# A change to a kernel

A Trainium2 kernel in raw Bass. Each change is traced through the code before it is run; then its result is given, and at the end why.

## The inputs

From the reference program:

~~~python
kernel_name = 'mk_flamingo_gated_d2_seqx_r8_6d8ba3'
~~~

The reference program's inputs, by name, type and shape:

~~~text
x: float32 [16, 128, 128]
ctx_1024: float32 [16, 77, 128]
g_xattn: float32 [2]
g_ffn: float32 [2]
L0_xattn_Wq: float32 [128, 128]
L0_xattn_bq: float32 [128]
L0_xattn_Wk: float32 [128, 128]
L0_xattn_bk: float32 [128]
L0_xattn_Wv: float32 [128, 128]
L0_xattn_bv: float32 [128]
L0_xattn_Wo: float32 [128, 128]
L0_xattn_bo: float32 [128]
L0_ffn_norm1_w: float32 [128]
L0_ffn_norm2_w: float32 [128]
L0_ffn_wq: float32 [128, 128]
L0_ffn_wk: float32 [128, 128]
L0_ffn_wv: float32 [128, 128]
L0_ffn_wo: float32 [128, 128]
L0_ffn_router_w: float32 [128, 8]
L0_ffn_sh_gate: float32 [128, 256]
L0_ffn_sh_up: float32 [128, 256]
L0_ffn_sh_down: float32 [256, 128]
L0_ffn_e_gate: float32 [8, 128, 256]
L0_ffn_e_up: float32 [8, 128, 256]
L0_ffn_e_down: float32 [8, 256, 128]
L1_xattn_w_sim: float32 [384]
L1_xattn_b_sim: float32 [1]
L1_xattn_W_qv: float32 [512, 128]
L1_xattn_b_qv: float32 [128]
L1_ffn_Wg: float32 [16, 128]
L1_ffn_We_gate: float32 [16, 64, 128]
L1_ffn_We_up: float32 [16, 64, 128]
L1_ffn_We_down: float32 [16, 128, 64]
L1_ffn_Ws_gate: float32 [256, 128]
L1_ffn_Ws_up: float32 [256, 128]
L1_ffn_Ws_down: float32 [128, 256]
L1_ffn_Wsg: float32 [1, 128]
~~~

## The kernel

This version passes the check below. Parts that the changes do not touch are left out, as marked.

~~~python
from contextlib import ExitStack
import concourse.bass as bass
from concourse import mybir
F32 = mybir.dt.float32
BF16 = mybir.dt.bfloat16
F32R = mybir.dt.float32r
I32 = mybir.dt.int32
U32 = mybir.dt.uint32
ALU = mybir.AluOpType
ACT = mybir.ActivationFunctionType
AX = mybir.AxisListType
P = 128
B = 16
D = 128
H = 16
DH = D // H
# ... lines 17 to 19 left out
G = 4
GB = B // G
GT = GB * P
# ... lines 23 to 29 left out
VZ_W = HB * (P + DH)
NQS, NKS, NKT, NVZ = 4, 3, 3, 4
# ... lines 32 to 41 stand in the diff
    TURNS = [(0, 4), (4, 8), (8, 10)]
    TURN_AT = [(0, 4), (0, 14), (0, 15), (0, 16), (0, 17), (1, 0), (1, 1), (1, 2), (1, 3), (1, 5)]
    RB = ((4, 5, 7, 5), (5, 5, 5, 5))
# ... lines 45 to 50 stand in the diff
        def sem(name):
            return ctx.enter_context(nc.semaphore(name))
        PS = ctx.enter_context(nc.psum_tensor("PS", [P, 8, 512], F32))
# ... lines 54 to 60 left out
        identf = sb("identf", [P, P])
        identb = sb("identb", [P, P], BF16)
# ... lines 63 to 71 left out
        wqv = sb("wqv", [P, 4, D])
# ... lines 73 to 76 left out
        W0H = [sb(f"W0H_{k}", [P, NC0 + 2, P], F32R) for k in KINDS]
        W0L = [sb(f"W0L_{k}", [P, NC0 + 2, P], F32R) for k in KINDS]
# ... lines 79 to 91 left out
        iota_i = sb("iota_i", [P, E1], I32)
        iota_e = sb("iota_e", [P, E1])
# ... lines 94 to 103 stand in the diff
        BCOL = sb("BCOL", [P, GB])
# ... lines 105 to 109 left out
        with ExitStack() as early:
# ... lines 111 to 140 left out
                        for t in (QT, QM))
# ... lines 142 to 148 stand in the diff
        SG, HH = work[2:4], work[4:6]
        HHI = [sb(f"HHI{u}", [P, GT], F32R) for u in range(LAG)]
        HLO = [sb(f"HLO{u}", [P, GT], F32R) for u in range(LAG)]
        YT = sb("YT", [P, GT])
        spare = [raw[k][:, c:c + GB, :].rearrange("p c d -> p (c d)") for k, c in ((0, NC1 + 2), (0, NC1 + 6), (1, NC1 + 2), (1, NC1 + 6))]
# ... lines 154 to 162 left out
        def stage(name, **by):
            made = {}
            for eng, names in by.items():
                for n in names.split():
# ... lines 167 to 182 stand in the diff
                                            "t32", "v", "k_sb", "max", "m", "rden", "ct", "z", "zs", "xn", "split_k", "split_q")}
        r_sem = [stage(f"r{m}", pe="t lg ct", act="h ht ct_sb", dve="e1 e2 cs" + " lg_sb top root" * (m == 0),
# ... lines 185 to 191 stand in the diff
        ln_chain, m_ln = sem("ln_chain"), sem("m_ln")
        block = ctx.enter_context(nc.Block())
# ... lines 194 to 201 stand in the diff
            n0, n1 = NCH
            def pick(*parts):
                return {c: [f for steps, lo, hi in parts if lo + c < hi for f in steps.get(lo + c, ())] for c in range(n0)}
# ... lines 205 to 217 left out
        def routed(p):
            return slice(0, GB) if p == 0 else slice(GB, B)
# ... lines 220 to 236 left out
        def _(sp):
            def tokens(g):
                sp.dma_start(X[:, g * GB:(g + 1) * GB, :], a["x"][g * GB:(g + 1) * GB].rearrange("b s d -> s b d")).then_inc(x_in[g], 16)
# ... lines 240 to 245 stand in the diff
            tokens(0)
# ... lines 247 to 250 left out
            sp.dma_start(gates[:, 0:2], row(a["g_xattn"], P)).then_inc(gates_in, 16)
            sp.dma_start(gates[:, 2:4], row(a["g_ffn"], P)).then_inc(gates_in, 16)
            sp.dma_start(bo_r[:], row(a["L0_xattn_bo"], P)).then_inc(gates_in, 16)
# ... lines 254 to 270 left out
            for k, n in enumerate(KINDS):
                r = raw[k % 2]
                if k == 2:
                    sp.wait_ge(halved, 1)
                if n == "down":
                    sp.dma_start(r[:, 0:NC0, :], a["L0_ffn_e_down"].rearrange("e (c f) d -> f (e c) d", c=F0 // P)).then_inc(raw_in[k], 16)
                    sp.dma_start(r[:, NC0:NC0 + 2, :], a["L0_ffn_sh_down"].rearrange("(c f) d -> f c d", f=P)).then_inc(raw_in[k], 16)
                else:
                    sp.dma_start(r[:, 0:NC0, :].rearrange("d (e f) c -> d e (f c)", e=E0),
                                 a["L0_ffn_e_" + n].rearrange("e d f -> d e f")).then_inc(raw_in[k], 16)
# ... lines 281 to 301 stand in the diff
                sp.wait_ge(m_sem["x"], 2 * G + 1 + k)
                at = slice(B - GB + 2 * k, B - GB + 2 * k + 2)
                sp.dma_start(out[at].rearrange("b s d -> s b d"), X[:, at, :]).then_inc(out_done, 16)
            sp.wait_ge(out_done, 16 * (G + 1))
        @block.gpsimd
        def _(pool):
# ... lines 308 to 310 left out
            def step(ins):
                n[0] += 1
                ins.then_inc(pool_c, 1)
                pool.wait_ge(pool_c, n[0])
            step(pool.memset(identf[:], 0.0))
            step(pool.affine_select(out=identf[:], in_=identf[:], compare_op=ALU.not_equal, fill=1.0, base=0,
                                    pattern=[[-1, P]], channel_multiplier=1))
            step(pool.memset(hmask[:], 1.0))
            step(pool.affine_select(out=hmask[:], in_=hmask[:], compare_op=ALU.is_ge, fill=0.0, base=0,
                                    pattern=[[-DH, H]], channel_multiplier=1))
            pool.affine_select(out=hmask[:], in_=hmask[:], compare_op=ALU.is_ge, fill=0.0, base=DH - 1,
                               pattern=[[DH, H]], channel_multiplier=-1).then_inc(consts, 1)
# ... lines 323 to 390 left out
            bias_group(2)
# ... lines 392 to 417 stand in the diff
            def normalised(b):
                k, i = b // HALF, b % HALF
                pool.tensor_scalar(Z[:, b, :], X[:, b, :], rs2[:, k, 0, i:i + 1], nmr[:, b:b + 1], ALU.mult, ALU.add).then_inc(b_sem["xn"], 1)
            def split_keys(b):
# ... lines 422 to 425 left out
                pool.tensor_tensor(S[:, :, 0:8], k, S[:, :, 8:16], ALU.subtract).then_inc(b_sem["split_k"], 1)
            def split_queries(b):
                q, S = T32[b % 2][:, 0, :].rearrange("p (h d) -> p h d", h=H), QS[b % NQS]
                pool.wait_ge(b_sem["hq"], b + 1)
                step(pool.tensor_tensor(q, q, S[:, :, 0:8], ALU.subtract))
                pool.memset(S[:, :, 48:50], 0.0)
                step(pool.tensor_copy(S[:, :, 32:48].rearrange("p h (c d) -> p h c d", c=2), q.unsqueeze(2).broadcast_to([P, H, 2, DH])))
# ... lines 433 to 441 stand in the diff
                        pool.wait_ge(raw_in[k], 32)
                    step(pool.tensor_copy(W0H[k][:, at, :], raw[k % 2][:, at, :]))
                    ins = pool.tensor_tensor(W0L[k][:, at, :], raw[k % 2][:, at, :], W0H[k][:, at, :].bitcast(F32), ALU.subtract)
# ... lines 445 to 454 left out
                    halves_of_weights(of(0))
# ... lines 456 to 462 stand in the diff
            batches(slot, 1, 2)
# ... lines 464 to 467 left out
            def token_scales(lo, n):
                at = slice(lo, lo + n)
                st, a_, b_, c_ = stats[:, at, :], p_a[:, 0:n], p_b[:, 0:n], p_c[:, 0:n]
# ... lines 471 to 484 left out
                pool.tensor_tensor(H2L[:, at], HT[m][side(m, g)][:], H2H[:, at].bitcast(F32), ALU.subtract).then_inc(r_sem[m]["low"], 1)
# ... lines 486 to 491 left out
                    pool.sem_inc(m_sem["yx"], 1)
# ... lines 493 to 499 left out
            def chunks(m, g, inserts):
                n = NCH[m]
                base = g * n + OFF[m][0]
# ... lines 503 to 509 left out
                pool.wait_ge(m_sem["hi"], base + k + 2)
                if not (start and k < LAG):
                    pool.wait_ge(m_sem["down"], base + k - (LAG - 1) + 1)
                t = turn_of(m, g, k)
                pool.tensor_tensor(HLO[t][:], HH[k % 2][:], HHI[t][:].bitcast(F32), ALU.subtract).then_inc(m_sem["lo"], 1)
# ... lines 515 to 549 left out
        def _(act):
# ... lines 551 to 606 left out
                act.wait_ge(b_sem["st"], 4 * b + j + 1)
# ... lines 608 to 623 left out
                    act.wait_ge(b_sem["st"], 4 * (b - 2) + 4)
                act.activation(QM[b % 2][:].rearrange("p c s -> p (c s)"), PS[:, 6, :].bitcast(BF16), ACT.Copy).then_inc(b_sem["qm_sb"], 1)
            def high(dst, b, i, signal):
# ... lines 627 to 638 left out
            def turned_tokens(m, g):
                R = r_sem[m]
                act.wait_ge(R["t"], g + 2)
                if m == 1:
                    act.wait_ge(R["lg"], g + 1)
                    act.wait_ge(R["low"], g + 1)
                elif g >= 2:
                    act.wait_ge(R["lg"], g)
                    act.wait_ge(R["low"], g)
                elif g == 1:
                    act.wait_ge(halved, 2)
                bank = RB[m][g if m == 0 else 0]
                scale = {"scale": n2w[:]} if m == 0 else {}
                act.activation(HT[m][side(m, g)][:], PS[:, bank, :], ACT.Copy, **scale).then_inc(R["ht"], 1)
                act.activation(H2H[:, bass.ds(g * GT, GT)], PS[:, bank, :], ACT.Copy, **scale).then_inc(R["ht"], 1)
            def scaled_tokens(g):
                if g == 0:
                    act.wait_ge(r_sem[0]["root"], 2)
                else:
                    act.wait_ge(r_sem[0]["scale"], 3 if g == G - 1 else 2)
                if g >= 2:
                    act.wait_ge(r_sem[0]["t"], g)
                for j in range(GB):
                    b = g * GB + j
                    ins = act.activation(HG[0][g % 2][:, j, :], Z[:, b, :], ACT.Copy, scale=rstd[:, b:b + 1])
                ins.then_inc(r_sem[0]["h"], 1)
            def tangents(p):
                act.wait_ge(r_sem[0]["e1"], 2 * p + 2)
                act.activation(PR[:, routed(p), :], PR[:, routed(p), :], ACT.Tanh, scale=0.5).then_inc(r_sem[0]["e1"], 1)
# ... lines 668 to 676 stand in the diff
                    exp(of(0), 1)
# ... lines 678 to 716 left out
            def chunks(m, g, inserts):
                n, per = NCH[m], MOE[m]["per"]
                base = g * n + OFF[m][0]
# ... lines 720 to 750 left out
            def matching(g):
# ... lines 752 to 777 left out
                def at_sb():
                    act.wait_ge(c_sem["at"], g + 2)
                    act.activation(AMT, PS[0:TC, 7, :], ACT.Copy).then_inc(c_sem["at_sb"], 1)
                def hq_sb():
                    act.wait_ge(c_sem["hq"], g + 2)
                    act.activation(HQ, PS[:, 7, :], ACT.Copy).then_inc(c_sem["hq_sb"], 1)
                def rtanh():
                    act.wait_ge(r_sem[1]["e1"], g * 2 + 2)
# ... lines 786 to 800 stand in the diff
            act.wait_ge(S["down"], every - LAG + 1)
            act.activation(HHI[(every - 1) % LAG][:], HH[1][:], ACT.Copy).then_inc(S["hi"], 1)
            act.wait_ge(S["down"], every + 1)
            act.wait_ge(S["yn"], 2 * G)
            for k in range(2):
                act.activation(YT[:, k * 2 * P:(k + 1) * 2 * P], PS[:, 6, k * 2 * P:(k + 1) * 2 * P], ACT.Copy).then_inc(S["yt"], 1)
        @block.vector
        def _(dve):
            class Chain:
                def __init__(self, s, per):
                    self.s, self.per, self.k, self.base = s, per, 0, 0
                def begin(self, i):
                    self.base, self.k = i * self.per, 0
                def __call__(self, ins, behind=0):
                    self.k += 1
                    ins.then_inc(self.s, 1)
                    if self.k > behind:
                        dve.wait_ge(self.s, self.base + self.k - behind)
                def end(self):
                    assert self.k == self.per, (self.k, self.per)
# ... lines 821 to 890 left out
                ins.then_inc(a_sem["st"], 1)
                dve.wait_ge(a_sem["st"], g + 1)
# ... lines 893 to 941 left out
                    dve.wait_ge(b_sem["st"], 4 * (b - NKT) + 4)
# ... lines 943 to 949 left out
                dve.tensor_tensor(CT[b % 2][:], PS[:, 7, 0:P], RDT[b % 2][:], ALU.mult).then_inc(b_sem["ct"], 1)
# ... lines 951 to 956 left out
            R0 = r_sem[0]
            ROOT = rstd[:, 0:GB]
            def mean_squares():
                ta, tb, st = t_a[:, 0:GB], t_b[:, 0:GB], stats[:, 0:GB, :]
# ... lines 961 to 965 left out
            def first_root():
                ta, tb, st = t_a[:, 0:GB], t_b[:, 0:GB], stats[:, 0:GB, :]
# ... lines 968 to 970 left out
            def better_root():
                ta, tb = t_a[:, 0:GB], t_b[:, 0:GB]
# ... lines 973 to 979 stand in the diff
                dve.tensor_copy(LG[:, at, 0:E0], PS[:, RB[0][g], 0:GB * E0].rearrange("p (b e) -> p b e", b=GB)).then_inc(R0["lg_sb"], 1)
                dve.wait_ge(R0["lg_sb"], g + 2)
                for b in range(g * GB, (g + 1) * GB):
                    ins = dve.max(top[:, b, :], LG[:, b, 0:E0])
                ins.then_inc(R0["top"], 1)
            def less_largest(p):
                at = routed(p)
                dve.wait_ge(R0["top"], 2 if p == 0 else G + 1)
                dve.tensor_tensor(PR[:, at, 0:E0], LG[:, at, 0:E0], top[:, at, 0:1].broadcast_to([P, at.stop - at.start, E0]), ALU.subtract)
                dve.tensor_tensor(PR[:, at, E0], top[:, at, 1], top[:, at, 0], ALU.subtract).then_inc(R0["e1"], 1)
# ... lines 990 to 993 left out
            def places(p, lo, hi):
                at = routed(p)
                nb = at.stop - at.start
# ... lines 997 to 1009 left out
            def difference_summed(p):
# ... lines 1011 to 1015 left out
                dve.scalar_tensor_tensor(out=wsel[:, at, 1], in0=PR[:, at, E0], scalar=-1.0, in1=t, op0=ALU.add, op1=ALU.mult).then_inc(R0["e2"], 1)
            def weights_in_place(p):
                at = routed(p)
                nb = at.stop - at.start
                w0, w1, cm, ct = wsel[:, at, 0], wsel[:, at, 1], comb[:, at, 0:E0], combt[:, at, 0:E0]
                dve.wait_ge(R0["e2"], 2 * p + 3)
                C0(dve.tensor_scalar(w0, w1, -0.5, 0.5, ALU.mult, ALU.add))
# ... lines 1023 to 1042 stand in the diff
                    row_maximum(of(3), 0)
                    row_maximum(of(3), 1)
# ... lines 1045 to 1047 left out
                    row_maximum(of(3), 2)
                if of(5) is not None:
# ... lines 1050 to 1057 stand in the diff
                    turned_keys(of(4))
                if of(3) is not None:
# ... lines 1060 to 1097 left out
            def logits_of(m, C, nb):
                EW = (E0, E1 + 1)[m]
# ... lines 1100 to 1103 left out
                C(ins)
            def two_largest(m, C, nb):
                take_wait()
                for b in range(nb):
# ... lines 1108 to 1125 stand in the diff
            def weights_of_two(g, C):
                w0, w1, sg = wsel[:, 0:GB, 0], wsel[:, 0:GB, 1], comb[:, 0:GB, E1]
                dve.wait_ge(r_sem[1]["e1"], g * 2 + 3)
# ... lines 1129 to 1148 stand in the diff
                base = g * n + OFF[m][0]
# ... lines 1150 to 1160 stand in the diff
                    dve.tensor_tensor(HH[c % 2][:], PS[:, 2 + c % 2, :], SG[c % 2][:], ALU.mult).then_inc(S["hid"], 1)
# ... lines 1162 to 1169 left out
            def residual(m, g):
# ... lines 1171 to 1179 left out
                if of_first:
# ... lines 1181 to 1184 left out
                    ins.then_inc(S["st"], 1)
            def turn(t):
                def go():
                    dve.wait_ge(turn_hi, t + 1)
                    c0, c1 = TURNS[t % 3]
                    dve.tensor_tensor(W1L[t // 3][:, c0:c1, :], PS[:, turn_bank(t), 0:(c1 - c0) * P].rearrange("p (c f) -> p c f", f=P),
# ... lines 1191 to 1197 stand in the diff
                    dve.wait_ge(c_sem["x"], i + 1)
# ... lines 1199 to 1222 left out
                    dve.tensor_copy(BCOL[:], PS[:, 5, P:P + GB]).then_inc(c_sem["bc"], 1)
                def product():
                    dve.wait_ge(c_sem["hq_sb"], g + 2)
                    dve.tensor_tensor(XH[:], PS[:, 7, :], XGT[:], ALU.mult).then_inc(c_sem["xh"], 1)
# ... lines 1227 to 1245 left out
                def route_a():
# ... lines 1247 to 1251 left out
                steps = [(5, norm), (s[0], mx), (s[1], bmax), (s[2], soft), (s[3], bcol), (s[4], product),
                         (s[5], weights), (s[6], update)]
# ... lines 1254 to 1267 stand in the diff
            dve.wait_ge(S["lo"], last + 1)
            t = last % LAG
            dve.tensor_tensor(HLO[t][:], HH[1][:], HHI[t][:].bitcast(F32), ALU.subtract).then_inc(S["lo"], 1)
            for k in range(2):
                dve.wait_ge(S["yn"], 2 * G + 1 + k)
# ... lines 1273 to 1276 left out
        def _(pe):
# ... lines 1278 to 1417 left out
                ins.then_inc(b_sem["st"], 1)
# ... lines 1419 to 1466 left out
                pe.wait_ge(b_sem["ct"], b + 1)
                pe.matmul(PS[:, 7, 360:488], CT[b % 2][:], wo[:], start=True, stop=True).then_inc(b_sem["wo"], 1)
            def logits(m, g):
                R, EW, w = r_sem[m], (E0, E1 + 1)[m], (wr0, wr1)[m]
# ... lines 1471 to 1475 left out
            def turn_tokens(m, g):
                R = r_sem[m]
                pe.wait_ge(R["h"], g + 2)
                if m == 1:
                    pe.wait_ge(R["ht"], g * 2 + 1)
                elif g == 2:
                    pe.wait_ge(b_sem["z"], B)
                elif g == 3:
                    pe.wait_ge(R["lg_sb"], 3)
# ... lines 1485 to 1496 stand in the diff
            def split_product(bank, high, low, x_high, x_low, start=True, stop=True):
                pe.matmul(PS[:, bank, :], high, x_high, start=start, stop=False)
                pe.matmul(PS[:, bank, :], high, x_low, start=False, stop=False)
                return pe.matmul(PS[:, bank, :], low, x_high, start=False, stop=stop)
            def first_gate(c):
# ... lines 1502 to 1512 stand in the diff
                if of(1) is not None:
                    scores_t(of(1), 2)
                if of(1) == B - 1:
                    scores_t(of(1), 3)
# ... lines 1517 to 1523 stand in the diff
                if of(1) == B - 1:
                    first_gate(1)
                elif of(1) is not None:
# ... lines 1527 to 1560 left out
                    turn_input(of(6))
# ... lines 1562 to 1568 stand in the diff
            pe.wait_ge(a_sem["v2_sb"], G)
# ... lines 1570 to 1594 left out
            def down(m, g, base, k, q):
                pe.wait_ge(S["lo"], base + k + 2)
# ... lines 1597 to 1603 stand in the diff
                pe.wait_ge(S["x"], q)
                if not isinstance(q, int):
                    pe.wait_ge(c_sem["xh"], q)
                elif q > 1:
                    pe.wait_ge(c_sem["xh"], {4: 3, 5: 3}.get(q, G) + 1)
# ... lines 1609 to 1613 left out
            def chunks(m, g, inserts):
                n, per = NCH[m], MOE[m]["per"]
                base = g * n + OFF[m][0]
                start = isinstance(g, int) and m == 0 and g == 0
                q = g + m * G
                xh, xl = H2H[:, bass.ds(g * GT, GT)], H2L[:, bass.ds(g * GT, GT)]
                before = 0 if m == 1 and isinstance(g, int) and g == 0 else m
                if m == 1:
                    pe.wait_ge(r_sem[1]["low"], g + 2)
# ... lines 1623 to 1644 stand in the diff
                        down(before, g - 1, base - NCH[before], NCH[before] + c - LAG, q)
# ... lines 1646 to 1649 left out
            def turn(t):
                def go():
                    bank = turn_bank(t)
                    if t == 9:
                        pe.wait_ge(turn_lo, 9)
# ... lines 1655 to 1661 stand in the diff
                        pe.wait_ge(turn_lo, t)
                    c0, c1 = TURNS[t % 3]
                    for c in range(c0, c1):
                        ins = pe.transpose(PS[:, bank, (c - c0) * P:(c - c0 + 1) * P], raw[(t // 3 + 1) % 2][:, c, :], identf[:])
                    ins.then_inc(turn_ps, 1)
                return go
            def matching(g):
# ... lines 1669 to 1689 left out
                    ins.then_inc(c_sem["at"], 1)
                def bbts():
                    pe.wait_ge(c_sem["bb"], g + 2)
                    pe.wait_ge(r_sem[1]["ct_sb"], g + 1)
# ... lines 1694 to 1701 left out
                    pe.wait_ge(c_sem["bc"], g + 2)
# ... lines 1703 to 1705 left out
                def outs():
                    pe.wait_ge(c_sem["xh"], g + 2)
                    pe.wait_ge(c_sem["wb"], g + 2)
                    for j in range(GB):
# ... lines 1710 to 1712 left out
                        ins = pe.matmul(o, XH[:, j * P:(j + 1) * P], wqv[:, 2, :], start=False, stop=True)
                    ins.then_inc(c_sem["o"], 1)
                def ct():
                    pe.wait_ge(r_sem[1]["cs"], g + 2)
# ... lines 1717 to 1732 stand in the diff
                down(1, G - 1, last_base, k, 2 * G - 1)
            pe.wait_ge(S["x"], 2 * G)
            for k in range(2):
                pe.wait_ge(S["yt"], 2 * G + 1 + k)
                for j in range(2):
                    ins = pe.transpose(PS[:, (7, 5)[k], j * P:(j + 1) * P], YT[:, (2 * k + j) * P:(2 * k + j + 1) * P], identf[:])
                ins.then_inc(S["yn"], 1)
# ... lines 1740 to 1759 left out
~~~

## The check

Each version is built for the chip and then run in the instruction-level simulator with its race detector on. The run must end, and the outputs must be finite and agree with the reference within bounds. A version can fail by a data race, a semaphore race, a deadlock, NaN or inf, wrong values, a read of memory that it has not written, or a refusal by the build. The simulator fills memory that was never written with NaN and refuses most reads of bytes that still belong to an earlier tile. The race detector takes semaphore waits and drains, with what follows from them, as order. Queue order serves between TensorE's matmuls and transposes, except in the row-tile case below; on another engine it does not order a compute instruction's write after an earlier compute instruction's read, whatever the distance. It also counts as data races, when nothing orders them, two engines on one PSUM bank and 32-partition quadrant, reads included; two matmuls from different row tiles of one tiling mode into one bank and quadrant; and two Pool instructions in which different Q7 cores both read or both write the same 16 partitions, the cores being counted from each operand's start partition. A wait on an engine's compute instruction covers its earlier compute instructions. Most reads of SBUF or PSUM bytes last written under another tensor's name are refused, padding included.

## Change 1, to the kernel above

~~~diff
--- before.py
+++ after.py
@@ -32,10 +32,9 @@
 E0, F0 = 8, 256
 E1, F1 = 16, 64
 KINDS = ("gate", "up", "down")
-PIECE = 32
 LAG = 3
+RING = 4
 HALVE = 2
-SELECT_AT = (3, 6, 9)
 def build(nc, a, out):
     NC0 = E0 * F0 // P
     NC1 = E1 * F1 // P
@@ -45,6 +44,8 @@
     MOE = [dict(n=NC0, s=2, per=F0 // P), dict(n=NC1, s=2, per=1)]
     NCH, NSC, NBC = (NC0 + 2, NC1 + 2), (NC0, NC1 + 2), (E0, NC1 + 1)
     OFF = [(0, 0, 0), (G * NCH[0], G * NSC[0], G * NBC[0])]
+    UNWEIGHTED = (2, 0)
+    WD = [nc.dram_tensor(f"WD{m}", (G, E, GT), F32) for m, E in enumerate((E0, E1 + 1))]
     with ExitStack() as ctx:
         def sb(name, shape, dt=F32):
             return ctx.enter_context(nc.sbuf_tensor(name, shape, dt))
@@ -94,10 +95,8 @@
         wsel = sb("wsel", [P, B, 2])
         comb = sb("comb", [P, B, E1 + 1])
         combt = sb("combt", [P, B, E1 + 1])
-        CS = sb("CS", [P, B, P], BF16)
-        sel0 = sb("sel0", [P, E0, P], BF16)
-        sel1 = sb("sel1", [P, NC1 + 1, P], BF16)
-        SEL = [sel0, sel1]
+        CW = sb("CW", [E1 + 1, GT])
+        BCW = [sb(f"BCW{r}", [P, GT]) for r in range(RING)]
         nmx, suma, rca, bt = (sb(n, [P, GB]) for n in ("nmx", "suma", "rca", "bt"))
         BB = sb("BB", [P, P])
         bm, bs = sb("bm", [GB, 1]), sb("bs", [GB, 2])
@@ -142,7 +141,6 @@
             KQ = [EX[g][:, 0:GB * NK].rearrange("p (b k) -> p b k", b=GB) for g in range(G)]
         H2H = sb("H2H", [P, B * P], F32R)
         H2L = sb("H2L", [P, B * P], F32R)
-        CWT = sb("CWT", [P, B * P], BF16)
         W1H = [sb(f"W1H_{k}", [P, NC1 + 2, P], F32R) for k in KINDS]
         W1L = [sb(f"W1L_{k}", [P, NC1 + 2, P], F32R) for k in KINDS]
         WH, WL = [W0H, W1H], [W0L, W1L]
@@ -167,16 +165,18 @@
                     made[n] = sem(f"{name}_{n}")
                     at_one[eng].append(made[n])
             return made
-        gates_in, bias_in, small_in, wkv_in, wa_in, wb_in, wr_in, wqv_in = (
-            sem(n) for n in ("gates_in", "bias_in", "small_in", "wkv_in", "wa_in", "wb_in", "wr_in", "wqv_in"))
+        gates_in, bias_in, small_in, wkv_in, wa_in, wb_in, wr_in = (
+            sem(n) for n in ("gates_in", "bias_in", "small_in", "wkv_in", "wa_in", "wb_in", "wr_in"))
         x_in = [sem(f"x_in{g}") for g in range(G)]
         ctx_in = [sem(f"ctx_in{k}") for k in range(2)]
-        raw_in = [sem(f"raw_in{k}") for k in range(6)]
+        raw_in = [sem(f"raw_in{k}") for k in range(3)]
         halved = sem("halved")
         turn_ps, turn_hi, turn_lo = sem("turn_ps"), sem("turn_hi"), sem("turn_lo")
         consts, pool_c, dve_c = sem("consts"), sem("pool_c"), sem("dve_c")
         tg_ready, pre_ps, pre_sb = sem("tg_ready"), sem("pre_ps"), sem("pre_sb")
         out_done = sem("out_done")
+        rows_out = sem("rows_out")
+        spread = [sem(f"spread{r}") for r in range(RING)]
         a_sem = {n: sem(f"a_{n}") for n in ("t", "kv", "kq", "v2", "s", "pt", "y", "y_half", "xt", "kq_sb", "v2_sb", "e", "pt_sb",
                                             "ln", "kv_sb", "mx", "d", "sum", "den", "p", "x", "st", "mv", "xn", "bq", "bias")}
         b_sem = {n: sem(f"b_{n}") for n in ("t", "qkv", "k_t", "q_t", "s", "qm_t", "st", "den", "wo", "xt", "hq", "hk", "q_sb", "qm_sb", "exp",
@@ -185,7 +185,7 @@
                        pool="low" + " scale" * (m == 0))
                  for m in range(2)]
         r_chain = [sem(f"r{m}_chain") for m in range(2)]
-        m_sem = stage("m", pe="bc g u down yn", act="silu hi yt", dve="scaled hid x st", pool="lo yx")
+        m_sem = stage("m", pe="g u down yn", act="silu hi yt", dve="scaled hid x st", pool="lo yx")
         c_sem = stage("c", pe="t s bt at bbt hq hc o", act="xn e3 xt exp bexp at_sb hq_sb",
                       dve="mx a bb bc hcr xh wb xu x mv", pool="cg xb sc")
         c_chain = sem("c_chain")
@@ -194,8 +194,10 @@
         def turn_of(m, g, c):
             assert NCH[0] % LAG == 0
             return (c if m == 0 else g * NCH[1] + c) % LAG
-        def first_of_expert(m, c):
-            return c % MOE[m]["per"] == 0 if c < MOE[m]["n"] else (m == 1 and c == MOE[m]["n"])
+        def weights_of(m, c):
+            return (c - 2) % NCH[0] if m == 0 else c
+        def load_of(m, c):
+            return (c - 2) // 2 if m == 0 else min(c, NC1)
         def turn_bank(t):
             return (7, 5)[TURN_AT[t][0]]
         def mixtures(eng, chunks, first_steps, second_steps, matching):
@@ -240,6 +242,30 @@
             def context(k, lo, hi):
                 at = slice(lo, hi)
                 sp.dma_start(ctx_nat[:, at, :], a["ctx_1024"][at].rearrange("b s d -> s b d")).then_inc(ctx_in[k], 16)
+            def spread_weights(m, g):
+                E = (E0, E1 + 1)[m]
+                q = m * G + g
+                sp.wait_ge(r_sem[m]["ct_sb"], g + 2)
+                sp.dma_start(WD[m][g], CW[0:E, :]).then_inc(rows_out, 16)
+                sp.wait_ge(rows_out, 16 * (q + 1))
+                for e in range(NBC[m]):
+                    k = g * NBC[m] + OFF[m][2] + e
+                    if k >= RING:
+                        sp.wait_ge(m_sem["scaled"], last_use(k - RING) + 2)
+                    if m == 0:
+                        what = WD[0][g, e:e + 1, :].broadcast_to([P, GT])
+                        sp.dma_start(BCW[k % RING][:], what).then_inc(spread[k % RING], 16)
+                    elif e < NC1:
+                        what = WD[1][g, 2 * e:2 * e + 2, :].unsqueeze(1).broadcast_to([2, F1, GT])
+                        sp.dma_start(BCW[k % RING][:], what).then_inc(spread[k % RING], 16)
+                    else:
+                        what = WD[1][g, E1:E1 + 1, :].broadcast_to([P, GT])
+                        sp.dma_start(BCW[k % RING][:], what).then_inc(spread[k % RING], 16)
+            def last_use(k):
+                if k < OFF[1][2]:
+                    return k // E0 * NSC[0] + k % E0 * 2 + 1
+                g, e = (k - OFF[1][2]) // NBC[1], (k - OFF[1][2]) % NBC[1]
+                return OFF[1][1] + g * NSC[1] + (e if e < NC1 else NSC[1] - 1)
             for i, n in enumerate(("Wk", "Wv")):
                 sp.dma_start(w_nat[:, i, :], a["L0_xattn_" + n]).then_inc(wkv_in, 16)
             context(0, 0, GB)
@@ -281,21 +307,26 @@
                     sp.dma_start(r[:, NC0:NC0 + 2, :].rearrange("d a c -> d (a c)"), a["L0_ffn_sh_" + n]).then_inc(raw_in[k], 16)
             sp.dma_start(wr1_nat[0:E1, :], a["L1_ffn_Wg"]).then_inc(wr_in, 16)
             sp.dma_start(wr1_nat[E1:E1 + 1, :], a["L1_ffn_Wsg"]).then_inc(wr_in, 16)
-            sp.dma_start(wqv[:], a["L1_xattn_W_qv"].rearrange("(k d) n -> d k n", d=D)).then_inc(wqv_in, 16)
+            sp.dma_start(wqv[:], a["L1_xattn_W_qv"].rearrange("(k d) n -> d k n", d=D)).then_inc(wr_in, 16)
             for k, n in enumerate(KINDS):
                 r = raw[(k + 1) % 2]
                 if k < 2:
                     sp.wait_ge(halved, k + 2)
                 else:
+                    spread_weights(0, 0)
                     sp.wait_ge(turn_ps, 3)
                 if n == "down":
                     sp.dma_start(r[:, 0:NC1, :].rearrange("d c (a f) -> d (c a) f", a=2),
-                                 a["L1_ffn_We_down"].rearrange("e d f -> d e f")).then_inc(raw_in[3 + k], 16)
-                    sp.dma_start(r[:, NC1:NC1 + 2, :].rearrange("d a f -> d (a f)"), a["L1_ffn_Ws_down"]).then_inc(raw_in[3 + k], 16)
+                                 a["L1_ffn_We_down"].rearrange("e d f -> d e f")).then_inc(raw_in[k], 16)
+                    sp.dma_start(r[:, NC1:NC1 + 2, :].rearrange("d a f -> d (a f)"), a["L1_ffn_Ws_down"]).then_inc(raw_in[k], 16)
                 else:
-                    sp.dma_start(r[:, 0:NC1, :], a[f"L1_ffn_We_{n}"].rearrange("(c a) f d -> (a f) c d", a=2)).then_inc(raw_in[3 + k], 16)
-                    sp.dma_start(r[:, NC1:NC1 + 2, :], a[f"L1_ffn_Ws_{n}"].rearrange("(c f) d -> f c d", f=P)).then_inc(raw_in[3 + k], 16)
+                    sp.dma_start(r[:, 0:NC1, :], a[f"L1_ffn_We_{n}"].rearrange("(c a) f d -> (a f) c d", a=2)).then_inc(raw_in[k], 16)
+                    sp.dma_start(r[:, NC1:NC1 + 2, :], a[f"L1_ffn_Ws_{n}"].rearrange("(c f) d -> f c d", f=P)).then_inc(raw_in[k], 16)
+            for g in range(1, G):
+                spread_weights(0, g)
+            spread_weights(1, 0)
             for g in range(G - 1):
+                spread_weights(1, g + 1)
                 sp.wait_ge(m_sem["x"], G + g + 2)
                 sp.dma_start(out[g * GB:(g + 1) * GB].rearrange("b s d -> s b d"), X[:, g * GB:(g + 1) * GB, :]).then_inc(out_done, 16)
             for k in range(2):
@@ -392,26 +423,11 @@
             for g in range(3, G):
                 normalised_group(g)
                 bias_group(g)
-            def clear_selectors():
+            def expert_numbers():
                 pool.iota(iota_i[:], pattern=[[1, E1]], base=0, channel_multiplier=0).then_inc(pool_c, 1)
                 n[0] += 1
-                pool.memset(sel0[:].bitcast(F32), 0.0)
-                step(pool.memset(sel1[:].bitcast(F32), 0.0))
-                step(pool.tensor_copy(iota_e[:], iota_i[:]))
-            def selectors(p):
-                step(pool.affine_select(out=sel0[:], in_=sel0[:], compare_op=ALU.not_equal, fill=1.0,
-                                        base=-PIECE * p, pattern=[[-1, E0], [0, P]], channel_multiplier=1))
-                step(pool.affine_select(out=sel1[:, 0:NC1, :].rearrange("p c (a f) -> p c a f", a=2),
-                                        in_=sel1[:, 0:NC1, :].rearrange("p c (a f) -> p c a f", a=2),
-                                        compare_op=ALU.not_equal, fill=1.0, base=-PIECE * p,
-                                        pattern=[[-2, NC1], [-1, 2], [0, F1]], channel_multiplier=1))
-                ins = pool.affine_select(out=sel1[:, NC1, :], in_=sel1[:, NC1, :],
-                                         compare_op=ALU.not_equal, fill=1.0, base=-PIECE * p - E1,
-                                         pattern=[[0, P]], channel_multiplier=1)
-                if p == 2:
-                    ins.then_inc(consts, 1)
-                else:
-                    step(ins)
+                pool.wait_ge(pool_c, n[0])
+                pool.tensor_copy(iota_e[:], iota_i[:]).then_inc(consts, 1)
             n0 = NC0 + 2
             pieces = [(k, c) for k in range(3) for c in range(0, n0, HALVE)]
             per_batch = -(-len(pieces) // (B - 2))
@@ -433,9 +449,7 @@
                 pool.tensor_tensor(S[:, :, 24:32], q, S[:, :, 32:40], ALU.subtract).then_inc(b_sem["split_q"], 1)
             def halves_of_weights(b):
                 if b == 1:
-                    clear_selectors()
-                if b in SELECT_AT:
-                    selectors(SELECT_AT.index(b))
+                    expert_numbers()
                 for k, c in pieces[max(b - 3, 0) * per_batch:max(b - 2, 0) * per_batch if b < B - 1 else len(pieces)]:
                     at = slice(c, c + HALVE)
                     if c == 0:
@@ -456,7 +470,6 @@
             scales_of_group(0)
             batches(slot, -3, -1)
             pool.memset(BB[:], 0.0)
-            step(pool.memset(CS[:].bitcast(F32), 0.0))
             step(pool.memset(bm[:], 0.0))
             batches(slot, -1, 1)
             scales_of_group(1)
@@ -668,9 +681,11 @@
             def tangent_of_two(p):
                 act.wait_ge(r_sem[0]["e2"], 2 * p + 2)
                 act.activation(wsel[:, routed(p), 1], wsel[:, routed(p), 1], ACT.Tanh, scale=0.5).then_inc(r_sem[0]["e2"], 1)
-            def turned_weights(k, bank, lo, n):
+            def turned_weights(k, bank):
                 act.wait_ge(r_sem[0]["ct"], k + 2)
-                act.activation(CWT[:, lo * P:(lo + n) * P], PS[:, bank, 0:n * P // 2].bitcast(BF16), ACT.Copy).then_inc(r_sem[0]["ct_sb"], 1)
+                if k >= 1:
+                    act.wait_ge(rows_out, 16 * k)
+                act.activation(CW[0:E0, :], PS[0:E0, bank, :], ACT.Copy).then_inc(r_sem[0]["ct_sb"], 1)
             def slot(of):
                 if of(0) is not None:
                     exp(of(0), 0)
@@ -786,15 +801,16 @@
                     act.activation(wsel[:, 0:GB, :], wsel[:, 0:GB, :], ACT.Tanh, scale=0.5).then_inc(r_sem[1]["e1"], 1)
                 def ct_sb():
                     act.wait_ge(r_sem[1]["ct"], g + 2)
-                    act.activation(CWT[:, bass.ds(g * GT, GT)], PS[:, 5, 0:GT // 2].bitcast(BF16), ACT.Copy).then_inc(r_sem[1]["ct_sb"], 1)
+                    act.wait_ge(rows_out, g * 16 + 16 * G)
+                    act.activation(CW[:], PS[0:E1 + 1, 5, :], ACT.Copy).then_inc(r_sem[1]["ct_sb"], 1)
                 r = (23, 24, 26, 29) if is_last(g) else (26, 27, 30, 34)
                 s = (12, 16, 17) if is_last(g) else (13, 16, 17)
                 return by_chunk((8, xn), (9, xt), (s[0], exps), (s[0], bexp), (s[1], at_sb), (s[2], hq_sb), (r[0], hn), (r[1], lambda: turned_tokens(1, g)),
                                 (r[2], rtanh), (r[3], ct_sb))
             mixtures(act, chunks, by_chunk(*turns(0, turn), (0, lambda: turned_tokens(0, 1)),
-                                           (0, lambda: turned_weights(0, 4, 0, GB)), (1, lambda: turned_tokens(0, 2)), (3, lambda: scaled_tokens(3)),
+                                           (0, lambda: turned_weights(0, 4)), (1, lambda: turned_tokens(0, 2)), (3, lambda: scaled_tokens(3)),
                                            (5, lambda: turned_tokens(0, 3)), (8, lambda: tangents(1)), (11, lambda: tangent_of_two(1)),
-                                           (16, lambda: turned_weights(1, 5, GB, 2 * GB)), (17, lambda: turned_weights(2, 5, 3 * GB, GB))),
+                                           (15, lambda: turned_weights(1, 5)), (16, lambda: turned_weights(2, 5)), (17, lambda: turned_weights(3, 5))),
                      by_chunk(*turns(1, turn)), matching)
             every = G * NCH[1] + OFF[1][0]
             act.wait_ge(S["hid"], every + 1)
@@ -973,7 +989,7 @@
                 lnc(dve.scalar_tensor_tensor(out=tb, in0=ROOT, scalar=-0.5, in1=ROOT, op0=ALU.mult, op1=ALU.mult))
                 lnc(dve.tensor_tensor(tb, tb, ta, ALU.mult))
                 lnc(dve.scalar_tensor_tensor(out=ROOT, in0=tb, scalar=1.5, in1=ROOT, op0=ALU.add, op1=ALU.mult))
-            C0 = Chain(r_chain[0], 18)
+            C0 = Chain(r_chain[0], 13)
             def logits_of_group(g):
                 at = slice(g * GB, (g + 1) * GB)
                 dve.wait_ge(R0["lg"], g + 2)
@@ -1023,20 +1039,7 @@
                 C0(dve.tensor_scalar(w1, w1, 0.5, 0.5, ALU.mult, ALU.add))
                 C0(dve.tensor_tensor(cm, cm, wsel[:, at, 0:1].broadcast_to([P, nb, E0]), ALU.mult))
                 C0(dve.tensor_tensor(ct, ct, wsel[:, at, 1:2].broadcast_to([P, nb, E0]), ALU.mult))
-                C0(dve.tensor_tensor(cm, cm, ct, ALU.add))
-            def weights_in_pieces(p):
-                at = routed(p)
-                cm = comb[:, at, 0:E0]
-                high = CS[:, at, 0:E0]
-                C0(dve.tensor_copy(high, cm))
-                C0(dve.tensor_tensor(cm, cm, high, ALU.subtract))
-            def lower_pieces(p):
-                at = routed(p)
-                cm = comb[:, at, 0:E0]
-                middle, low = (CS[:, at, k * PIECE:k * PIECE + E0] for k in (1, 2))
-                C0(dve.tensor_copy(middle, cm))
-                C0(dve.tensor_tensor(cm, cm, middle, ALU.subtract))
-                dve.tensor_copy(low, cm).then_inc(R0["cs"], 1)
+                dve.tensor_tensor(cm, cm, ct, ALU.add).then_inc(R0["cs"], 1)
                 C0.end()
             def slot(of):
                 if of(3) is not None:
@@ -1050,8 +1053,6 @@
                     values_apart(of(5))
                 if of(1) == B - 1:
                     weights_in_place(0)
-                    weights_in_pieces(0)
-                    lower_pieces(0)
                 if of(1) is not None:
                     context(of(1))
                 if of(4) is not None:
@@ -1108,18 +1109,21 @@
                     ins = dve.max_index(topi[:, b, :], top[:, b, :], LG[:, b, 0:(E0, E1)[m]])
                 C(ins)
                 C(dve.tensor_copy(topf[:, 0:nb, :], topi[:, 0:nb, 0:2]))
-            def places_of_two(m, C, nb):
+            def places_of_two(m, g, C, nb):
                 E = (E0, E1)[m]
-                dve.wait_ge(consts, 3)
+                if isinstance(g, int) and g == 0:
+                    dve.wait_ge(r_sem[0]["ct"], G + 1)
+                dve.wait_ge(r_sem[m]["ct"], g + 1)
                 io = iota_e[:, 0:E].unsqueeze(1).broadcast_to([P, nb, E])
                 for k, to in ((0, comb), (1, combt)):
                     C(dve.tensor_tensor(to[:, 0:nb, 0:E], io, topf[:, 0:nb, k:k + 1].broadcast_to([P, nb, E]), ALU.is_equal))
-            def weighted_places(m, C, nb):
+            def weighted_places(m, g, C, nb):
                 E = (E0, E1)[m]
                 cm, ct = comb[:, 0:nb, 0:E], combt[:, 0:nb, 0:E]
                 for k, to in ((0, cm), (1, ct)):
                     C(dve.tensor_tensor(to, to, wsel[:, 0:nb, k:k + 1].broadcast_to([P, nb, E]), ALU.mult))
-                C(dve.tensor_tensor(cm, cm, ct, ALU.add))
+                dve.tensor_tensor(cm, cm, ct, ALU.add).then_inc(r_sem[m]["cs"], 1)
+                C.end()
             def differences_of_two():
                 dve.tensor_copy(wsel[:, 0:GB, 0], LG[:, 0:GB, E1])
                 dve.tensor_tensor(wsel[:, 0:GB, 1], top[:, 0:GB, 1], top[:, 0:GB, 0], ALU.subtract).then_inc(r_sem[1]["e1"], 1)
@@ -1129,20 +1133,6 @@
                 C(dve.tensor_scalar(sg, w0, 0.5, 0.5, ALU.mult, ALU.add))
                 C(dve.tensor_scalar(w0, w1, -0.5, 0.5, ALU.mult, ALU.add))
                 C(dve.tensor_scalar(w1, w1, 0.5, 0.5, ALU.mult, ALU.add))
-            def in_pieces(m, g, C, nb):
-                R, E = r_sem[m], (E0, E1)[m]
-                EW = E + m
-                dve.wait_ge(R["ct"], g + 1)
-                cf = comb[:, 0:nb, 0:EW]
-                for p in range(3):
-                    piece = CS[:, 0:nb, p * PIECE:p * PIECE + EW]
-                    ins = dve.tensor_copy(piece, cf)
-                    if p == 2:
-                        ins.then_inc(R["cs"], 1)
-                    else:
-                        C(ins)
-                        C(dve.tensor_tensor(cf, cf, piece, ALU.subtract))
-                C.end()
             S = m_sem
             def chunks(m, g, inserts):
                 n, per = NCH[m], MOE[m]["per"]
@@ -1150,11 +1140,16 @@
                 start = isinstance(g, int) and m == 0 and g == 0
                 for c in range(n):
                     dve.wait_ge(S["silu"], base + c + 2)
-                    if c < NSC[m]:
-                        e = min(c // per, (n - 2) // per)
-                        dve.wait_ge(S["bc"], g * NBC[m] + OFF[m][2] + e + 2)
-                        dve.tensor_tensor(SG[c % 2][:], SG[c % 2][:], PS[:, 4, :], ALU.mult).then_inc(S["scaled"], 1)
-                        dve.wait_ge(S["scaled"], g * NSC[m] + OFF[m][1] + c + 2)
+                    if c >= UNWEIGHTED[m]:
+                        e = load_of(m, c)
+                        if m == 0:
+                            r, uses = e % RING, g * (E0 // RING) + e // RING + 1
+                        else:
+                            k = OFF[1][2] + g * NBC[1] + e
+                            r, uses = k % RING, k // RING + 1
+                        dve.wait_ge(spread[r], 16 * uses)
+                        dve.tensor_tensor(SG[c % 2][:], SG[c % 2][:], BCW[r][:], ALU.mult).then_inc(S["scaled"], 1)
+                        dve.wait_ge(S["scaled"], g * NSC[m] + OFF[m][1] + c - UNWEIGHTED[m] + 2)
                     dve.wait_ge(S["u"], base + c + 2)
                     if not (start and c < 2):
                         dve.wait_ge(S["lo"], base + c)
@@ -1191,7 +1186,7 @@
                                       W1H[t // 3][:, c0:c1, :].bitcast(F32), ALU.subtract).then_inc(turn_lo, 1)
                 return go
             CC = Chain(c_chain, 3)
-            CR = Chain(r_chain[1], 16)
+            CR = Chain(r_chain[1], 11)
             def matching(g):
                 def norm(i=g, lo=0):
                     dve.wait_ge(S["st"], 1 + (min(i + 1, G) if isinstance(i, int) else i + 1))
@@ -1254,14 +1249,14 @@
                 if is_last(g):
                     steps += [(21, lambda: norm(G, GB))]
                 r = (25, 25, 26, 26, 27) if is_last(g) else (28, 29, 30, 31, 32)
-                steps += [(r[0], route_a), (r[1], lambda: two_largest(1, CR, GB)), (r[2], lambda: places_of_two(1, CR, GB)),
-                          (r[3], lambda: (weights_of_two(g, CR), weighted_places(1, CR, GB))), (r[4], lambda: in_pieces(1, g, CR, GB))]
+                steps += [(r[0], route_a), (r[1], lambda: two_largest(1, CR, GB)), (r[2], lambda: places_of_two(1, g, CR, GB)),
+                          (r[3], lambda: (weights_of_two(g, CR), weighted_places(1, g, CR, GB)))]
                 return by_chunk(*steps)
             dve.memset(gstats[:], 1.0)
             mixtures(dve, chunks, by_chunk(*turns(0, turn, 9), (2, lambda: logits_of_group(1)), (3, lambda: logits_of_group(2)),
                                            (5, lambda: indices(GB, 10)), (7, lambda: logits_of_group(3)), (7, lambda: less_largest(1)),
                                            (8, lambda: places(1, 10, B)), (9, lambda: difference_of_two(1)), (10, lambda: difference_summed(1)),
-                                           (12, lambda: weights_in_place(1)), (13, lambda: weights_in_pieces(1)), (14, lambda: lower_pieces(1))),
+                                           (12, lambda: weights_in_place(1))),
                      by_chunk(*turns(1, turn, 9), (7, lambda: ffn_input(2)), (8, lambda: ffn_input(3))), matching)
             last = G * NCH[1] + OFF[1][0] - 1
             dve.wait_ge(S["hi"], last + 2)
@@ -1485,12 +1480,12 @@
                 for j in range(GB):
                     ins = pe.transpose(PS[:, RB[m][g if m == 0 else 0], j * P:(j + 1) * P], HG[m][side(m, g)][:, j, :], identf[:])
                 ins.then_inc(R["t"], 1)
-            def turn_weights(k, bank, lo, n):
+            def turn_weights(k, bank):
                 pe.wait_ge(r_sem[0]["cs"], 2 if k == 0 else 3)
-                if k == 2:
-                    pe.wait_ge(r_sem[0]["ct_sb"], 3)
-                for j in range(n):
-                    ins = pe.transpose(PS[:, bank, :].bitcast(BF16)[:, j * P:(j + 1) * P], CS[:, lo + j, :], identb[:])
+                if k >= 2:
+                    pe.wait_ge(r_sem[0]["ct_sb"], k + 1)
+                for j in range(GB):
+                    ins = pe.transpose(PS[0:E0, bank, j * P:(j + 1) * P], comb[:, k * GB + j, 0:E0], identf[:])
                 ins.then_inc(r_sem[0]["ct"], 1)
             S = m_sem
             H2_0 = H2H[:, 0:GT], H2L[:, 0:GT]
@@ -1502,11 +1497,11 @@
                 pe.wait_ge(r_sem[0]["low"], 2)
                 pe.wait_ge(halved, 1)
                 pe.wait_ge(b_sem["max"], 4 * B - 1 + c)
-                split_product(c, W0H[0][:, c, :], W0L[0][:, c, :], *H2_0).then_inc(S["g"], 1)
+                split_product(c, W0H[0][:, weights_of(0, c), :], W0L[0][:, weights_of(0, c), :], *H2_0).then_inc(S["g"], 1)
             def first_up(c):
                 pe.wait_ge(halved, 2)
                 pe.wait_ge(b_sem["exp"], 4 * B - 1 + c)
-                split_product(2 + c, W0H[1][:, c, :], W0L[1][:, c, :], *H2_0).then_inc(S["u"], 1)
+                split_product(2 + c, W0H[1][:, weights_of(0, c), :], W0L[1][:, weights_of(0, c), :], *H2_0).then_inc(S["u"], 1)
             def slot(of):
                 if of(2) is not None:
                     scores(of(2), 3)
@@ -1517,7 +1512,7 @@
                 if of(0) == B - 1:
                     turn_tokens(0, 1)
                     keep_going(2, PS[:, 6, 0:P])
-                    turn_weights(0, 4, 0, GB)
+                    turn_weights(0, 4)
                     keep_going(4, PS[:, 6, 0:P])
                 if of(0) is not None:
                     project_out(of(0))
@@ -1562,7 +1557,7 @@
                 if of(4) is not None:
                     turn_queries(of(4))
                 if of(3) == B - 1:
-                    pe.wait_ge(wr_in, 16 * 3)
+                    pe.wait_ge(wr_in, 16 * 4)
                     logits(0, 0)
             turn_input(0)
             turn_group(3)
@@ -1597,7 +1592,8 @@
                 if k == 0:
                     pe.wait_ge(S["yt"], q + 1)
                 t = turn_of(m, g, k)
-                split_product(6, WH[m][2][:, k, :], WL[m][2][:, k, :], HHI[t][:], HLO[t][:],
+                w = weights_of(m, k)
+                split_product(6, WH[m][2][:, w, :], WL[m][2][:, w, :], HHI[t][:], HLO[t][:],
                               start=(k == 0), stop=(k == NCH[m] - 1)).then_inc(S["down"], 1)
             def turn_out(q):
                 pe.wait_ge(S["yt"], q + 1)
@@ -1623,22 +1619,12 @@
                 elif isinstance(g, int) and g == 1:
                     pe.wait_ge(r_sem[0]["low"], G + 1)
                 for c in range(n):
+                    w = weights_of(m, c)
                     if not (start and c < 2):
                         pe.wait_ge(S["silu"], base + c)
-                        split_product(c % 2, WH[m][0][:, c, :], WL[m][0][:, c, :], xh, xl).then_inc(S["g"], 1)
+                        split_product(c % 2, WH[m][0][:, w, :], WL[m][0][:, w, :], xh, xl).then_inc(S["g"], 1)
                         pe.wait_ge(S["hid"], base + c)
-                        split_product(2 + c % 2, WH[m][1][:, c, :], WL[m][1][:, c, :], xh, xl).then_inc(S["u"], 1)
-                    if start and c == 0:
-                        pe.wait_ge(consts, 3)
-                        pe.wait_ge(r_sem[0]["ct_sb"], 2)
-                    if first_of_expert(m, c):
-                        e = c // per
-                        if c == 0 and m == 1:
-                            pe.wait_ge(r_sem[1]["ct_sb"], g + 2)
-                        elif c == 0 and isinstance(g, int) and g == 1:
-                            pe.wait_ge(r_sem[0]["ct_sb"], 4)
-                        pe.wait_ge(S["scaled"], g * NSC[m] + OFF[m][1] + e * per + 1)
-                        pe.matmul(PS[:, 4, :], SEL[m][:, e, :], CWT[:, bass.ds(g * GT, GT)], start=True, stop=True).then_inc(S["bc"], 1)
+                        split_product(2 + c % 2, WH[m][1][:, w, :], WL[m][1][:, w, :], xh, xl).then_inc(S["u"], 1)
                     if c >= LAG:
                         down(m, g, base, c - LAG, q)
                     elif not start:
@@ -1655,7 +1641,7 @@
                         pe.transpose(PS[:, bank, 0:E1 + 1], wr1_nat[:], identf[0:E1 + 1, 0:E1 + 1]).then_inc(turn_ps, 1)
                         return
                     if t % 3 == 0:
-                        pe.wait_ge(raw_in[3 + t // 3], 32)
+                        pe.wait_ge(raw_in[t // 3], 64)
                     if t == 0:
                         pe.wait_ge(r_sem[0]["lg_sb"], 4)
                     else:
@@ -1717,16 +1703,15 @@
                     if not is_last(g):
                         pe.wait_ge(c_sem["bexp"], g + 3)
                     for j in range(GB):
-                        ins = pe.transpose(PS[:, 5, :].bitcast(BF16)[:, j * P:(j + 1) * P], CS[:, j, :], identb[:])
+                        ins = pe.transpose(PS[0:E1 + 1, 5, j * P:(j + 1) * P], comb[:, j, 0:E1 + 1], identf[:])
                     ins.then_inc(r_sem[1]["ct"], 1)
                 r = (24, 25, 29) if is_last(g) else (27, 28, 34)
                 s = (10, 11, 16, 17, 18, 20) if is_last(g) else (11, 12, 16, 17, 19, 21)
                 return by_chunk((9, t), (s[0], sims), (s[1], bts), (s[2], ats), (s[3], bbts), (s[3], hqs), (s[4], hcs), (s[5], outs),
                                 (r[0], lambda: turn_tokens(1, g)), (r[1], lambda: logits(1, g)), (r[2], ct))
-            pe.wait_ge(wqv_in, 16)
             mixtures(pe, chunks, by_chunk((1, lambda: logits(0, 1)), (1, lambda: turn_tokens(0, 2)),
                                           (2, lambda: logits(0, 2)), (4, lambda: turn_tokens(0, 3)), (6, lambda: logits(0, 3)), *turns(0, turn),
-                                          (16, lambda: turn_weights(1, 5, GB, 2 * GB)), (17, lambda: turn_weights(2, 5, 3 * GB, GB))),
+                                          (15, lambda: turn_weights(1, 5)), (16, lambda: turn_weights(2, 5)), (17, lambda: turn_weights(3, 5))),
                      by_chunk(*turns(1, turn), (8, lambda: pe.wait_ge(turn_hi, 10))), matching)
             last_base = (G - 1) * NCH[1] + OFF[1][0]
             for k in range(NCH[1] - LAG, NCH[1]):
~~~

### Trace

1. The diff in order.
 - Constants: `PIECE` and `SELECT_AT` go; `RING = 4`, `UNWEIGHTED = (2, 0)` and DRAM tensors `WD0`, `WD1` arrive.
 - SBUF: `CS`, `sel0`, `sel1`, `CWT` go; `CW` [17, 512] and four `BCW` [128, 512] in F32 arrive.
 - Semaphores: `wqv_in` folds into `wr_in`, `raw_in` shrinks from 6 to 3, `rows_out` and `spread[0..3]` arrive, `m_bc` goes.
 - Helpers `weights_of` and `load_of`; SP gains `spread_weights`.
 - Pool loses the selectors; `consts` still ends with an increment.
 - ACT: `turned_weights(k, bank)` copies [8, 512] into `CW`, now for k = 0..3, at chunks 15, 16, 17 for k = 1..3.
 - DVE: the pieces go, the chain lengths become 13 and 11, and scaling reads `BCW`.
 - PE: fp32 transposes of `comb` replace the CS ones; the broadcast matmul goes with its waits; weight index `w`; `wr_in` 64 and `raw_in` 64.

2. Space. Removed per partition: CS 4096, sel0 2048, sel1 2304, CWT 4096, in all 12544 bytes. Added: 2048 + 4 × 2048 = 10240. SBUF use falls.

3. Chain counts. C0 loses the final add, whose increment now goes to `cs`, and the two steps in each of `weights_in_pieces` and `lower_pieces`: 18 − 5 = 13. CR loses four piece steps and the add: 16 − 5 = 11. Both agree.

4. Can the shared `raw_in[k]` be met by the wrong increments? Pool waits 32 on `raw_in[k]`. The second load increments `raw_in[0]` after `halved` 2, `raw_in[1]` after 3, and `raw_in[2]` later still. Pool's earlier wait on each index precedes those `halved` counts. PE waits for 64, which takes all four DMAs. `wr_in` gains one DMA, and the printed wait rises to 64. Closed.

5. The ring. For m = 0, g = 0, loads 0..3 go out at once. Load 4 waits `scaled` ≥ `last_use(0)` + 2 = 3. `scaled` starts at 1 and weighted chunks 0 and 1 (c = 2, 3, both using e = 0) bring it to 3. Load 7 waits for 7 + 2 = 9, which is c = 9. For g = 3, e = 7, k = 31: r = 3 and uses = 3·2 + 1 + 1 = 8, matching k//4 + 1. For m = 1, g = 0, e = 0, k = 32: r = 0 and uses = 9. Slots and counts agree. Each slot has one load in flight, so no early partial count can satisfy a wait.

6. Does SP deadlock? `spread_weights(0, 0)` ends once c = 9 is scaled. Then it waits `turn_ps` 3, from turn 2 at (0, 15). The third raw load serves turn 6 at (1, 1). `spread_weights(0, 1)` waits `ct_sb` 3, from ACT at chunk 15, and is needed at c = 2 of group 1. No cycle shows.

7. `CW` reuse. `turned_weights(k)` waits `rows_out` 16k, so the store of the preceding rows has landed. For m = 1 the wait 16·4 + 16g covers stores 0..G+g−1. SP reads `WD` only after `rows_out` reaches 16(q+1); the Trainium skill's DMA page makes the full completion count the ordering between dependent DMAs. Closed.

8. `comb` reuse. `places_of_two` first runs among the chunks of group 2, behind DVE's waits for `u` there, which PE gives after the k = 3 transposes; for the following groups it waits `r1_ct` ≥ g + 1. The overwrite follows the reads.

9. The removed broadcast block took these lines with it: `elif c == 0 and isinstance(g, int) and g == 1: pe.wait_ge(r_sem[0]["ct_sb"], 4)`. In the old version ct_sb 4 was the last of three copies, the one out of bank 5. Who uses bank 5 next? `turn_bank(t)` is `(7, 5)[TURN_AT[t][0]]`, and TURN_AT[5] = (1, 0), so PE's turn 5 writes bank 5 at chunk 0 of group 1. The last reader before it is now ACT's `turned_weights(3, 5)` at chunk 17 of group 0, whose increment brings `ct_sb` to 5.

10. Does another wait order turn 5 after that read? PE at g = 1, c = 0 has base 18.
 - `silu` ≥ 18 is chunk 16's silu, since chunk c gives c + 2. That does not reach ACT's work at chunk 17.
 - `hid` ≥ 18 is chunk 16 on DVE.
 - `down` of k = 15 waits `lo` ≥ 17, chunk 15. The ACT epilogue has one `hi` left after the loop, so `hi` of 15 belongs to about chunk 16.
 - `r0_low` ≥ G + 1 comes from tokens copied at ACT chunk 5.
 - Turn 5 itself: t % 3 is 2, so no `raw_in` wait; it waits `turn_lo` ≥ 5.

11. Could `turn_lo` 5 cover it? DVE's turn 4 waits `turn_hi` 5, from ACT's turn 4 at chunk 17. The ACT list is `by_chunk(*turns(0, turn), ..., (17, lambda: turned_weights(3, 5)))`, so turn 4 stands before `turned_weights(3)` at that chunk. A wait on turn 4 covers ACT's earlier instructions, not the later copy. PE's own `turn_weights(3)` waits `ct_sb` 4, the k = 2 copy. No printed PE wait reaches `ct_sb` 5 before turn 5. The bodies of `turns` and the ACT chunk loop are left out, but `silu` 18 cannot reach a chunk-17 insert whichever side of the silu the inserts take.

12. The overlap: ACT reads `PS[0:E0, 5, :]`, partitions 0..7, all 512 columns. PE transposes into `PS[:, 5, 0:256]`, partitions 0..127 (turn 5 covers chunks 8 and 9, so 256 columns). Bank 5 and quadrant 0 are shared, and columns 0..255 are overwritten. The PSUM page of the Trainium skill names a TensorE write against a ScalarE access in one bank and quadrant as a collision.

13. Remaining places. The spread of m = 1 gives a [2, 64, 512] source to a [128, 512] destination. Element counts agree at 65536; whether the builder demands equal shapes is not shown, so it stays a smaller risk. `weights_of(0, c)` gives 16, 17, 0..15, used alike for gate, up and down; start and stop still follow k. Values agree.

14. Weighing: the ring, counts, chains and DRAM staging hold. The removed `ct_sb` wait leaves PE's turn 5 unordered with ACT's last copy out of bank 5, on every schedule as far as waits go. A build refusal over the broadcast DMA shape is the lesser alternative. The forecast is a data race on PSUM bank 5.

Verdict before the run: it fails with a data race (chance of passing: 13 in 100).

### Result

The version deadlocked.

~~~text
DeadlockException: Deadlock detected!
simulate(): machine quiescent with 41 timeline(s) still parked — deadlock:
  core 0 I-139: parked on SemWait { wait: SyncWait { sync_type: semaphore, id: 218, ant_name: Some("m_scaled"), wait_mode: sem_ge_imm, wait_value: Some(19), wait_reg: None }, receive_overhead_ns: 0 }
  core 0 I-2009: parked on SemWait { wait: SyncWait { sync_type: semaphore, id: 127, ant_name: Some("rows_out"), wait_mode: sem_ge_imm, wait_value: Some(48), wait_reg: None }, receive_overhead_ns: 8 }
  core 0 I-3731: parked on SemWait { wait: SyncWait { sync_type: semaphore, id: 215, ant_name: Some("m_silu"), wait_mode: sem_ge_imm, wait_value: Some(20), wait_reg: None }, receive_overhead_ns: 11 }
  core 0 I-7262: parked on SemWait { wait: SyncWait { sync_type: semaphore, id: 119, ant_name: Some("turn_lo"), wait_mode: sem_ge_imm, wait_value: Some(6), wait_reg: None }, receive_overhead_ns: 29 }
[cut]
~~~

## Trying a fix

SP waits `scaled` 19: `last_use(8)` + 2 = 16 + 1 + 2, so load 12, expert 4 of group 1, needs that group's first two scalings. ACT waits `rows_out` 48 in `turned_weights(3, 5)`, for group 2's store. DVE waits `silu` 20, group 1's chunk 0, which ACT gives only afterwards. PE's `turn_lo` 6 follows from DVE. The added `spread_weights` sets it off: group 2's store stands behind group 1's ring loads, while ACT needs it before group 0 ends. Step 6 missed this cycle. A repair must take groups 1 to 3 out of `CW` before those loads; splitting off the store does so and keeps the ring and one `CW`. The bank 5 slip of steps 9 to 12 stands too: turn 5 needs `ct_sb` 5.

~~~diff
--- before.py
+++ after.py
@@ -243,5 +243,5 @@
                 at = slice(lo, hi)
                 sp.dma_start(ctx_nat[:, at, :], a["ctx_1024"][at].rearrange("b s d -> s b d")).then_inc(ctx_in[k], 16)
-            def spread_weights(m, g):
+            def store_weights(m, g):
                 E = (E0, E1 + 1)[m]
                 q = m * G + g
@@ -249,4 +249,5 @@
                 sp.dma_start(WD[m][g], CW[0:E, :]).then_inc(rows_out, 16)
                 sp.wait_ge(rows_out, 16 * (q + 1))
+            def spread_weights(m, g):
                 for e in range(NBC[m]):
                     k = g * NBC[m] + OFF[m][2] + e
@@ -314,4 +315,5 @@
                     sp.wait_ge(halved, k + 2)
                 else:
+                    store_weights(0, 0)
                     spread_weights(0, 0)
                     sp.wait_ge(turn_ps, 3)
@@ -324,7 +326,11 @@
                     sp.dma_start(r[:, NC1:NC1 + 2, :], a[f"L1_ffn_Ws_{n}"].rearrange("(c f) d -> f c d", f=P)).then_inc(raw_in[k], 16)
             for g in range(1, G):
+                store_weights(0, g)
+            for g in range(1, G):
                 spread_weights(0, g)
+            store_weights(1, 0)
             spread_weights(1, 0)
             for g in range(G - 1):
+                store_weights(1, g + 1)
                 spread_weights(1, g + 1)
                 sp.wait_ge(m_sem["x"], G + g + 2)
@@ -1647,4 +1653,6 @@
                     else:
                         pe.wait_ge(turn_lo, t)
+                    if t == 5:
+                        pe.wait_ge(r_sem[0]["ct_sb"], 5)
                     c0, c1 = TURNS[t % 3]
                     for c in range(c0, c1):
~~~

The three stores now need only ACT's copies, so `rows_out` 48 arrives without any scaling of group 1. Store order, and with it every `rows_out` count, is unchanged; no space is added. PE's new wait needs ACT's last copy of group 0, which needs nothing of PE's later turns. For m = 1 the stores still follow the preceding loads, but `ct_sb` there likely comes late enough. The removed `consts` wait and the broadcast of expert pairs remain the risks. Chance of passing: 72 in 100.

The patched version passed the check.

The run confirms that the cycle is gone; it was not run on a chip. The patch cures it, but group 1's ring loads now also wait for group 3's store. "must take groups 1 to 3 out" is too strong: 16·3 counts groups 0 to 2. Turn 5's overlap with ACT's last copy goes; the patch was not run without that wait, so no run shows the need for it. The three stores need more than ACT's copies: they still follow group 0's ring loads and SP's wait for `turn_ps` 3, but no scaling of group 1. The m = 1 timing was a guess at left-out lines.

## Why change 1 failed

The rule comes from the code: each queue stops at its wait, so a store that releases an engine must not follow loads that need that engine's later work. Before the change `CWT` held columns for all groups on chip, and SP had no part in it. The semaphore cycle would hang a chip too; the Trainium skill's page on hangs lists unsatisfiable waits as a cause.

For bank 5 the rule is a wait on its last reader before the next engine writes it; the removed `ct_sb` 4 gave that.

The trace in hindsight. Step 6 failed. It wrote "No cycle shows" after following SP no further than the first wait of `spread_weights(0, 1)`. Step 5 followed loads 0 to 7 and then slot counts at k = 31 and 32, skipping k = 12, whose wait needs chunks of group 1 itself. Step 7 quoted `rows_out` 16k without asking whether SP could issue the third store by chunk 17. Step 14's claim that the ring and the DRAM staging hold falls with them, while its counts and chains stand; its forecast named a data race where the run ended in a deadlock.

The race of steps 9 to 12 is not in the message, but the printed waits support it; the bodies of `turns` and of the ACT chunk loop are left out. If the parked `turn_lo` wait is PE's turn 6, PE had already issued turn 5 into bank 5 while ACT's copy of k = 3 was parked. No run reported the race. The patched version orders the two by PE's wait for `ct_sb` 5. Step 9 calls the last old copy "the one out of bank 5", but the old k = 1 copy read bank 5 too; its conclusion does not turn on this.

To carry over. When one queue issues both a store that releases an engine and ring loads that wait for later use of the ring, run the ring past the group boundary and check that each store is issued before the first load whose wait needs work that the released engine does only after that store.
